# Stored-half scores moved from the Vector engine to ScalarE (Relu) and GpSimd (subtract), with two new semaphores and a reordered ELU Exp

A Trainium2 kernel in raw Bass, reviewed for correctness before it was run.

## The reference

~~~python
import numpy as np
import jax
import jax.numpy as jnp
def _softmax(x, axis=-1):
    return jax.nn.softmax(x, axis=axis)
def _gelu(x):
    return jax.nn.gelu(x, approximate=True)
def _silu(x):
    return jax.nn.silu(x)
def _sigmoid(x):
    return jax.nn.sigmoid(x)
def _layernorm(x, axis=-1, eps=1e-5):
    m = jnp.mean(x, axis=axis, keepdims=True)
    v = jnp.var(x, axis=axis, keepdims=True)
    return (x - m) / jnp.sqrt(v + eps)
def _scatter_add(tgt, idx, src, axis=0):
    return tgt.at[idx].add(src)
def _segment_sum(src, seg, n):
    return jax.ops.segment_sum(src, seg, n)
kernel_name = 'mk_adj_preln_d1_adj_256_011546'
def setup_inputs(seed: int = 0):
    np.random.seed(seed)
    _w = jnp.asarray
    def _rec_inputs():
        import jax
        import jax.numpy as jnp
        _gk = jax.random.key(seed)
        x = -0.0005207 + 1.001 * jax.random.normal(jax.random.fold_in(_gk, 1), (8, 2048, 256), jnp.float32)
        _a = jax.random.bernoulli(jax.random.fold_in(_gk, 2), 0.00195312, (8, 2048, 2048))
        adj = _a.astype(jnp.int32)
        return x, adj
    x, adj = _rec_inputs()
    def _L0_gnn_setup():
        import jax, jax.numpy as jnp
        import numpy as np
        ALPHA = 0.2
        MASK_FILL = -9000000000000000.0
        key = jax.random.key(seed)
        k1, k2, k3, k4 = jax.random.split(key, 4)
        bs, N, fin, fout = (4, 2048, 256, 256)
        h = jax.random.normal(k1, (bs, N, fin), dtype=jnp.float32)
        attn_mask = jax.random.randint(k2, (bs, N, N), 0, 2, dtype=jnp.int32)
        W = jax.random.normal(k3, (fin, fout), dtype=jnp.float32) * 0.0884
        a = jax.random.normal(k4, (2 * fout, 1), dtype=jnp.float32) * 0.105
        return {'h': h, 'attn_mask': attn_mask, 'W': W, 'a': a}
    _L0_gnn_all = _L0_gnn_setup()
    _L0_gnn_in = {k: v for k, v in _L0_gnn_all.items() if k in ('W', 'a', )}
    del _L0_gnn_all
    return {
        "x": x,
        "adj": adj,
        "L0_gnn_W": _L0_gnn_in["W"],
        "L0_gnn_a": _L0_gnn_in["a"],
    }
def reference(x, adj, L0_gnn_W, L0_gnn_a):
    import jax
    import jax.numpy as jnp
    def _L0_gnn_ref(h, attn_mask, W, a):
        import jax, jax.numpy as jnp
        import numpy as np
        ALPHA = 0.2
        MASK_FILL = -9000000000000000.0
        fout = W.shape[1]
        Wh = jnp.einsum('bnf,fo->bno', h, W)
        a1 = a[:fout, 0]
        a2 = a[fout:, 0]
        f1 = Wh @ a1
        f2 = Wh @ a2
        e = f1[:, :, None] + f2[:, None, :]
        e = jnp.where(e >= 0, e, ALPHA * e)
        attention = jnp.where(attn_mask > 0, e, MASK_FILL)
        attention = jax.nn.softmax(attention, axis=1)
        h_prime = jnp.einsum('bij,bjo->bio', attention, Wh)
        return jax.nn.elu(h_prime)
    h = jnp.maximum(_layernorm(x, axis=-1), 0.0)
    x = x + _L0_gnn_ref(h, adj, L0_gnn_W, L0_gnn_a)
    return x
_drawn_inputs = setup_inputs
def setup_inputs(seed=0):
    import zlib
    import numpy as np
    out = dict(_drawn_inputs(seed))
    spreads = {}
    factors = {}
    for name, (base, spread) in spreads.items():
        noise = np.random.default_rng([zlib.crc32(name.encode()), seed]).standard_normal(out[name].shape)
        drawn = base * np.exp(spread * noise) if base else spread * noise
        out[name] = jnp.asarray(drawn.astype(out[name].dtype))
    for name, factor in factors.items():
        out[name] = (out[name] * factor).astype(out[name].dtype)
    return out
~~~

## The kernel before

This version passed the check below.

~~~python
from contextlib import ExitStack
from math import log
import concourse.bass as bass
from concourse import mybir
ALU = mybir.AluOpType
ACT = mybir.ActivationFunctionType
AX_X = mybir.AxisListType.X
F32 = mybir.dt.float32
F16 = mybir.dt.float16
BF16 = mybir.dt.bfloat16
I32 = mybir.dt.int32
ABSMAX = bass.bass_isa.ReduceOp.absmax
P = 128
ALPHA = 0.2
EPS = 1e-5
NOT_AN_EDGE = 2.0 ** 56
P_BITS = 14
W_TOP = 16.0
def graph_attention(nc, x, adj, W, a, out):
    B, N, F = x.shape
    FO = W.shape[1]
    C = N // P
    HALF = N // 2
    NB = HALF // P
    G = C // 2
    KC = F // P
    FW = FO + 2
    R = 4
    assert F == FO == 256 and C == 16 and NB == 8 and G == 8
    with ExitStack() as ctx:
        def sb(name, shape, dt):
            return ctx.enter_context(nc.sbuf_tensor(name, shape, dt))
        def psum(name, shape, dt):
            return ctx.enter_context(nc.psum_tensor(name, shape, dt))
        def sem(name):
            return ctx.enter_context(nc.semaphore(name))
        raw = sb("raw", [P, 2, C, P], I32)
        neg = sb("neg", [P, 2, C, P], BF16)
        f1_row = sb("f1_row", [P, N], F32)
        f1_row_leaky = sb("f1_row_leaky", [P, N], F32)
        prob = sb("prob", [P, 2, N], F32)
        direct = sb("direct", [P, 2, 2, HALF], F16)
        stored = sb("stored", [P, 2, G, 2, HALF], F16)
        wh = sb("wh", [P, C, FO], F32)
        v = sb("v", [P, C, 2, FO], F16)
        part = sb("part", [P, NB, FO], F32)
        z_direct = sb("z_direct", [P, NB, FO], F32)
        z_st = sb("z_st", [P, R, FO], F32)
        elu = sb("elu", [P, R, FO], F32)
        x_in = sb("x_in", [P, 2, F], F32)
        y = sb("y_st", [P, R, FO], F32)
        xn = sb("xn", [P, 2, F], F32)
        h_t = sb("h_t", [P, 2, 2, KC, P], F16)
        f12 = sb("f12", [P, C, 2], F32)
        f1_rest = sb("f1_rest", [P, 2, C], F32)
        f1_cols = sb("f1_cols", [P, 3, C], BF16)
        f1_parts = sb("f1_parts", [3 * C, P], BF16)
        pick = sb("pick", [3 * C, C, P], BF16)
        ident = sb("ident", [P, P], F32)
        ident_b = sb("ident_b", [P, P], BF16)
        w_flat, w_abs, a_flat, a_abs = (prob[:, 0, i * 512:(i + 1) * 512] for i in range(4))
        w_nat = w_flat.rearrange("p (k o) -> p k o", k=KC)
        a_row = a_flat.rearrange("p (s o) -> p s o", s=2)
        w_cat = prob[:, 1, 0:KC * FW].rearrange("p (k o) -> p k o", k=KC)
        w_hi = sb("w_hi", [P, KC, FW], F16)
        w_lo = sb("w_lo", [P, KC, FW], F16)
        tops = sb("tops", [P, 8], F32)
        stats = sb("stats", [P, 2, 6], F32)
        mv = sb("mv", [P, 2, 2], F32)
        var_eps = sb("var_eps", [P, 2], F32)
        rstd = sb("rstd", [P, 2], F32)
        minus_half = sb("minus_half", [P, 1], F32)
        top = sb("top", [P, 2, 2], F32)
        shift = sb("shift", [P, 2], F32)
        total = sb("total", [P, 2], F32)
        inv_total = sb("inv_total", [P, 2], F32)
        acc = psum("acc", [P, NB, FO], F32)
        acc_st = psum("acc_st", [P, 512], F32)
        tp = psum("tp", [P, 2, 512], F32)
        pre = psum("pre", [P, 512], F32)
        tp_b = [tp[:, h, :].bitcast(BF16) for h in range(2)]
        raw_in = [sem(f"raw_in{i}") for i in range(2)]
        x_in_s = [sem(f"x_in_s{i}") for i in range(2)]
        x_res_in = [sem(f"x_res_in{i}") for i in range(R)]
        y_out = [sem(f"y_out{i}") for i in range(R)]
        w_in = sem("w_in")
        ident_0 = sem("ident_0")
        ident_f = sem("ident_f")
        ident_ready = sem("ident_ready")
        pick_ready = sem("pick_ready")
        const_ready = sem("const_ready")
        set_v = sem("set_v")
        w_max = sem("w_max")
        w_max_all = sem("w_max_all")
        w_ready = sem("w_ready")
        neg_ready = sem("neg_ready")
        tp_ready = sem("tp_ready")
        half_ready = sem("half_ready")
        row_scores = sem("row_scores")
        shift_ready = sem("shift_ready")
        prob_ready = sem("prob_ready")
        hi_direct = sem("hi_direct")
        hi_stored = sem("hi_stored")
        lo_direct = sem("lo_direct")
        lo_stored = sem("lo_stored")
        inv_ready = sem("inv_ready")
        v_hi = sem("v_hi")
        v_ready = sem("v_ready")
        direct_done = sem("direct_done")
        stored_done = sem("stored_done")
        part_ready = sem("part_ready")
        z_stored = sem("z_stored")
        z_direct_ready = sem("z_direct_ready")
        z_relu = sem("z_relu")
        z_exp = sem("z_exp")
        elu_ready = sem("elu_ready")
        y_ready = sem("y_ready")
        stats_s = sem("stats_s")
        mv_s = sem("mv_s")
        var_s = sem("var_s")
        rstd_s = sem("rstd_s")
        xn_ready = sem("xn_ready")
        xt_ready = sem("xt_ready")
        ht_hi = sem("ht_hi")
        ht_ready = sem("ht_ready")
        wh_ps = sem("wh_ps")
        f_ready = sem("f_ready")
        wh_ready = sem("wh_ready")
        f1_chain = sem("f1_chain")
        f1_tp = sem("f1_tp")
        f1_parts_ready = sem("f1_parts_ready")
        f1_piece = sem("f1_piece")
        f1_row_ready = sem("f1_row_ready")
        f1_scaled = sem("f1_scaled")
        passed_dve = sem("passed_dve")
        passed_pe = sem("passed_pe")
        passed_sp = sem("passed_sp")
        k_out = tops[:, 5:6]
        k_f = tops[:, 6:7]
        LAST = B * C - 1
        def walk(eng, step):
            for j in range(-1, C):
                step(-1, j, -C + j)
            for j in range(C - 1):
                step(0, j, j)
            with eng.Fori(1, B - 1) as b:
                for j in range(-1, C - 1):
                    step(b, j, C + j)
            for j in range(-1, C):
                step(B - 1, j, LAST + 1 - C + j)
            for j in range(C):
                step(B, j, LAST + 1 + j)
        def chunk(s):
            return 0 <= s <= LAST
        def wait(eng, sem, count):
            if not isinstance(count, int) or count > 0:
                eng.wait_ge(sem, count)
        BEGUN = {**{q + 1: [q] for q in range(7)}, 8: [7, 8], 9: [9, 10], 10: [11], 11: [12], 12: [13], 13: [14, 15]}
        def begun(j, s):
            return BEGUN.get(j, []) if s >= C else []
        def output_rows(b, i):
            r = (NB + i if i < NB else i - NB) * P
            return b - 1, slice(r, r + P)
        def h_prime(i):
            return z_st[:, i % R, :] if i < NB else z_direct[:, i - NB, :]
        block = ctx.enter_context(nc.Block())
        @block.sync
        def _(sp):
            sp.dma_start(w_nat, W.rearrange("(k p) o -> p k o", p=P)).then_inc(w_in, 16)
            sp.dma_start(a_flat,
                         a.rearrange("o one -> one o").to_broadcast([P, 2 * FO])).then_inc(w_in, 16)
            def step(b, j, s):
                t = C * b + j
                if chunk(s + 17):
                    wait(sp, xn_ready, t + 16)
                    c = j + 17
                    sp.dma_start(x_in[:, c % 2, :], x[b + c // C, c % C * P:(c % C + 1) * P, :]
                                 ).then_inc(x_in_s[c % 2], 16)
                if chunk(s + 2):
                    wait(sp, neg_ready, t + 1)
                    c = j + 2
                    sp.dma_start(raw[:, c % 2], adj[b + c // C].rearrange("(c p) j -> p c j", p=P)[
                        :, :, c % C * P:(c % C + 1) * P]).then_inc(raw_in[c % 2], 16)
                for i in begun(j, s):
                    if i >= R:
                        sp.wait_ge(y_out[i % R], 16 * (R * (b - 1) + i // R))
                        sp.sem_inc(passed_sp, 1)
                    bo, rows = output_rows(b, i)
                    sp.dma_start(y[:, i % R, :], x[bo, rows, :]).then_inc(x_res_in[i % R], 16)
                for i in begun(j - 1, s):
                    sp.wait_ge(y_ready, C * (b - 1) + i + 1)
                    bo, rows = output_rows(b, i)
                    sp.dma_start(out[bo, rows, :], y[:, i % R, :]).then_inc(y_out[i % R], 16)
                if s >= C and j == C - 2:
                    for i in range(R):
                        sp.wait_ge(y_out[i], 16 * R * b)
                    sp.sem_inc(passed_sp, 1)
            walk(sp, step)
            for i in range(R):
                sp.wait_ge(y_out[i], 16 * R * B)
        @block.tensor
        def _(pe):
            def step(b, j, s):
                t = C * b + j
                def make_wh():
                    pe.wait_ge(ht_ready, t + 16)
                    if s == -15:
                        pe.wait_ge(w_ready, 1)
                    h = h_t[:, (j + 15) % 2]
                    terms = [(h_hilo, w, k) for h_hilo, w in ((0, w_hi), (0, w_lo), (1, w_hi)) for k in range(KC)]
                    for m, (part_h, w, k) in enumerate(terms):
                        last = nc.tensor.matmul(pre[:, 0:FW], h[:, part_h, k, :], w[:, k, :],
                                                start=(m == 0), stop=(m == len(terms) - 1))
                    last.then_inc(wh_ps, 1)
                if chunk(s + 15) and j == 0:
                    make_wh()
                if j == 0 and chunk(s):
                    pe.wait_ge(f1_chain, 5 * (b + 1))
                    wait(pe, half_ready, 2 * t)
                    if s == 0:
                        pe.wait_ge(pick_ready, 1)
                    pe.wait_ge(ident_ready, 1)
                    pe.sem_inc(passed_pe, 1)
                    nc.tensor.transpose(tp_b[0][0:3 * C, 0:P], f1_cols[:].rearrange("p s c -> p (s c)"),
                                        ident_b[:]).then_inc(f1_tp, 1)
                    pe.wait_ge(f1_parts_ready, b + 1)
                    for piece in range(4):
                        if piece >= 2:
                            pe.wait_ge(f1_scaled, 4 * b + piece - 1)
                        for m in range(4):
                            last = nc.tensor.matmul(tp[:, piece % 2, m * P:(m + 1) * P], pick[:, 4 * piece + m, :],
                                                    f1_parts[:], start=True, stop=True)
                        last.then_inc(f1_piece, 1)
                if chunk(s):
                    pe.wait_ge(neg_ready, t + 1)
                    if s == 0:
                        pe.wait_ge(ident_ready, 1)
                    for h in range(2):
                        wait(pe, half_ready, 2 * (t - 1) + h + 1)
                        if j == 0:
                            pe.wait_ge(f1_scaled, 4 * b + 3 + h)
                        for m in range(NB):
                            last = nc.tensor.transpose(tp_b[h][:, m * P:(m + 1) * P], neg[:, j % 2, h * NB + m, :],
                                                       ident_b[:])
                        last.then_inc(tp_ready, 1)
                if G <= s - 1 <= LAST + G:
                    ju = (j - 1) % C
                    q = ju % G
                    group = (ju // G + 1) % 2
                    pe.wait_ge(lo_stored, t - 1 - q)
                    if s - 1 > G:
                        if 1 <= ju <= G:
                            pe.wait_ge(z_stored, G * (b + (j - 1) // C - 1) + ju)
                        elif ju == 0:
                            pe.wait_ge(part_ready, G * (b + (j - 1) // C))
                        else:
                            pe.wait_ge(part_ready, G * (b + (j - 1) // C) + ju - G)
                    for c in range(G):
                        p_st = stored[:, group, c]
                        v_c = v[:, group * G + c]
                        rows = slice(q * P, (q + 1) * P)
                        nc.tensor.matmul(acc_st[:, 0:FO], p_st[:, 0, rows], v_c[:, 0, :], start=(c == 0), stop=False)
                        nc.tensor.matmul(acc_st[:, 0:FO], p_st[:, 0, rows], v_c[:, 1, :], start=False, stop=False)
                        last = nc.tensor.matmul(acc_st[:, 0:FO], p_st[:, 1, rows], v_c[:, 0, :], start=False,
                                                stop=(c == G - 1))
                    last.then_inc(stored_done, 1)
                if chunk(s + 15) and j != 0:
                    make_wh()
                if chunk(s - 1):
                    ju = (j - 1) % C
                    pe.wait_ge(lo_direct, t)
                    pe.wait_ge(v_ready, t)
                    if ju == 0:
                        wait(pe, z_direct_ready, b + (j - 1) // C)
                    p_d = direct[:, ju % 2]
                    for m in range(NB):
                        rows = slice(m * P, (m + 1) * P)
                        nc.tensor.matmul(acc[:, m, :], p_d[:, 0, rows], v[:, ju, 0, :],
                                         start=(ju == 0 and m % 2 == 0), stop=False, skip_group_check=True)
                        nc.tensor.matmul(acc[:, m, :], p_d[:, 0, rows], v[:, ju, 1, :],
                                         start=False, stop=False, skip_group_check=True)
                        last = nc.tensor.matmul(acc[:, m, :], p_d[:, 1, rows], v[:, ju, 0, :],
                                                start=False, stop=(ju == C - 1), skip_group_check=True)
                    last.then_inc(direct_done, 1)
                if chunk(s + 16):
                    pe.wait_ge(xn_ready, t + 17)
                    wait(pe, wh_ready, t + 16)
                    if s == -16:
                        pe.wait_ge(ident_f, 1)
                    for k in range(KC):
                        last = nc.tensor.transpose(pre[:, k * P:(k + 1) * P], xn[:, j % 2, k * P:(k + 1) * P], ident[:])
                    last.then_inc(xt_ready, 1)
            walk(pe, step)
        @block.scalar
        def _(act):
            def step(b, j, s):
                t = C * b + j
                if chunk(s + 15):
                    act.wait_ge(xt_ready, t + 16)
                    wait(act, wh_ps, t + 14)
                    nc.scalar.activation(h_t[:, (j + 15) % 2, 0].rearrange("p k c -> p (k c)"), pre[:, 0:F], ACT.Relu
                                         ).then_inc(ht_hi, 1)
                for i in begun(j - 1, s):
                    if i >= R:
                        act.wait_ge(y_ready, C * (b - 1) + i - R + 1)
                    if i < NB:
                        act.wait_ge(z_stored, G * (b - 1) + i + 1)
                    nc.scalar.activation(elu[:, i % R, :], h_prime(i), ACT.Relu, scale=-1.0).then_inc(z_relu, 1)
                if j == 0 and chunk(s):
                    for piece in range(4):
                        cols = slice(piece * 512, (piece + 1) * 512)
                        act.wait_ge(f1_piece, 4 * b + piece + 1)
                        nc.scalar.copy(f1_row[:, cols], tp[:, piece % 2, :]).then_inc(f1_row_ready, 1)
                        nc.scalar.mul(f1_row_leaky[:, cols], tp[:, piece % 2, :], ALPHA).then_inc(f1_scaled, 1)
                if chunk(s):
                    act.wait_ge(half_ready, 2 * t + 2)
                    act.wait_ge(shift_ready, t + 1)
                    wait(act, inv_ready, t - 1)
                    nc.scalar.activation(prob[:, j % 2, :], prob[:, j % 2, :], ACT.Exp, scale=-1.0,
                                         bias=shift[:, j % 2:j % 2 + 1],
                                         accum_out=total[:, j % 2:j % 2 + 1]).then_inc(prob_ready, 1)
                if chunk(s):
                    act.wait_ge(prob_ready, t + 1)
                    wait(act, direct_done, t - 1)
                    nc.scalar.copy(direct[:, j % 2, 0, :], prob[:, j % 2, 0:HALF]).then_inc(hi_direct, 1)
                    if j % G == 0:
                        wait(act, stored_done, t - G)
                    nc.scalar.copy(stored[:, j % C // G, j % G, 0, :], prob[:, j % 2, HALF:N]).then_inc(hi_stored, 1)
                if chunk(s + 15):
                    act.wait_ge(wh_ps, t + 16)
                    act.wait_ge(f_ready, t + 16)
                    wait(act, v_ready, t)
                    nc.scalar.activation(wh[:, (j + 15) % C, :], pre[:, 0:FO], ACT.Copy, scale=2.0 ** P_BITS
                                         ).then_inc(wh_ready, 1)
                if j == 1 and s >= C:
                    act.wait_ge(direct_done, C * b)
                    nc.scalar.activation(z_direct[:].rearrange("p m o -> p (m o)"), acc[:].rearrange("p m o -> p (m o)"),
                                         ACT.Copy, scale=k_out).then_inc(z_direct_ready, 1)
                if chunk(s - 1) and s - 1 >= G and (j - 1) % C >= G:
                    act.wait_ge(stored_done, t - G)
                    nc.scalar.activation(part[:, (j - 1) % G, :], acc_st[:, 0:FO], ACT.Copy, scale=k_out
                                         ).then_inc(part_ready, 1)
                for i in begun(j - 1, s):
                    act.wait_ge(z_relu, C * (b - 1) + i + 1)
                    nc.scalar.activation(elu[:, i % R, :], elu[:, i % R, :], ACT.Exp, scale=-1.0).then_inc(z_exp, 1)
            walk(act, step)
        @block.vector
        def _(dve):
            links = [0]
            def link(ins):
                links[0] += 1
                ins.then_inc(set_v, 1)
                dve.wait_ge(set_v, links[0])
            dve.wait_ge(w_in, 32)
            nc.vector.scalar_tensor_tensor(out=w_abs, in0=w_flat, scalar=-1.0, in1=w_flat, op0=ALU.mult,
                                           op1=ALU.max)
            link(nc.vector.scalar_tensor_tensor(out=a_abs, in0=a_flat, scalar=-1.0, in1=a_flat, op0=ALU.mult,
                                                op1=ALU.max))
            nc.vector.reduce_max(tops[:, 0:1], w_abs, AX_X).then_inc(w_max, 1)
            link(nc.vector.reduce_max(tops[:, 1:2], a_abs, AX_X))
            dve.wait_ge(w_max_all, 1)
            link(nc.vector.tensor_scalar(tops[:, 2:3], tops[:, 1:2], 1e-30, None, ALU.max))
            link(nc.vector.tensor_scalar(tops[:, 3:4], tops[:, 7:8], 1e-30, None, ALU.max))
            link(nc.vector.reciprocal(tops[:, 0:2], tops[:, 2:4]))
            link(nc.vector.tensor_scalar(tops[:, 4:5], tops[:, 1:2], W_TOP, None, ALU.mult))
            link(nc.vector.tensor_scalar(tops[:, 5:6], tops[:, 3:4], 2.0 ** -P_BITS / W_TOP, None, ALU.mult))
            link(nc.vector.tensor_scalar(tops[:, 6:7], tops[:, 3:4], tops[:, 2:3], None, ALU.mult))
            link(nc.vector.tensor_scalar(tops[:, 6:7], tops[:, 6:7], -1.0 / W_TOP, None, ALU.mult))
            link(nc.vector.tensor_scalar(a_flat, a_flat, tops[:, 0:1], None, ALU.mult))
            link(nc.vector.tensor_scalar(w_cat[:, :, 0:FO], w_nat, tops[:, 4:5], None, ALU.mult))
            for k in range(KC):
                for side in range(2):
                    link(nc.vector.tensor_tensor(w_abs[:, 0:FO], w_cat[:, k, 0:FO], a_row[:, side, :], ALU.mult))
                    link(nc.vector.reduce_sum(w_cat[:, k, FO + side:FO + side + 1], w_abs[:, 0:FO], AX_X))
            link(nc.vector.tensor_scalar(w_cat[:, :, FO + 1:FW], w_cat[:, :, FO + 1:FW], 1.0 - ALPHA, None, ALU.mult))
            link(nc.vector.tensor_copy(w_hi[:], w_cat))
            nc.vector.tensor_tensor(w_lo[:], w_cat, w_hi[:], ALU.subtract).then_inc(w_ready, 1)
            def step(b, j, s):
                t = C * b + j
                def take_f():
                    dve.wait_ge(wh_ps, t + 16)
                    nc.vector.tensor_scalar(f12[:, (j + 15) % C, :], pre[:, FO:FW], k_f, None, ALU.mult
                                            ).then_inc(f_ready, 1)
                def split_h():
                    dve.wait_ge(ht_hi, t + 16)
                    nc.vector.scalar_tensor_tensor(out=h_t[:, (j + 15) % 2, 1].rearrange("p k c -> p (k c)"), in0=pre[:, 0:F],
                                                   scalar=0.0, in1=h_t[:, (j + 15) % 2, 0].rearrange("p k c -> p (k c)"),
                                                   op0=ALU.max, op1=ALU.subtract).then_inc(ht_ready, 1)
                if j == 0 and chunk(s + 15):
                    split_h()
                if j == 0 and chunk(s):
                    take_f()
                    dve.wait_ge(f_ready, t + 16)
                    f1 = f12[:, :, 0]
                    nc.vector.tensor_copy(f1_cols[:, 0, :], f1).then_inc(f1_chain, 1)
                    dve.wait_ge(f1_chain, 5 * b + 1)
                    nc.vector.tensor_tensor(f1_rest[:, 0, :], f1, f1_cols[:, 0, :], ALU.subtract).then_inc(f1_chain, 1)
                    dve.wait_ge(f1_chain, 5 * b + 2)
                    nc.vector.tensor_copy(f1_cols[:, 1, :], f1_rest[:, 0, :]).then_inc(f1_chain, 1)
                    dve.wait_ge(f1_chain, 5 * b + 3)
                    nc.vector.tensor_tensor(f1_rest[:, 1, :], f1_rest[:, 0, :], f1_cols[:, 1, :], ALU.subtract
                                            ).then_inc(f1_chain, 1)
                    dve.wait_ge(f1_chain, 5 * b + 4)
                    nc.vector.tensor_copy(f1_cols[:, 2, :], f1_rest[:, 1, :]).then_inc(f1_chain, 1)
                    dve.wait_ge(f1_tp, b + 1)
                    nc.vector.tensor_copy(f1_parts[:], tp_b[0][0:3 * C, 0:P]).then_inc(f1_parts_ready, 1)
                if chunk(s):
                    if j == 0:
                        dve.wait_ge(f1_scaled, 4 * (b + 1))
                    wait(dve, lo_stored, t - 1)
                    nc.vector.scalar_tensor_tensor(out=prob[:, j % 2, :], in0=f1_row[:], scalar=f12[:, j % C, 1:2],
                                                   in1=f1_row_leaky[:], op0=ALU.add, op1=ALU.min
                                                   ).then_inc(row_scores, 1)
                if chunk(s + 15) and j != 0:
                    split_h()
                if chunk(s):
                    dve.wait_ge(row_scores, t + 1)
                    for h in range(2):
                        half = slice(h * HALF, (h + 1) * HALF)
                        dve.wait_ge(tp_ready, 2 * t + h + 1)
                        dve.sem_inc(passed_dve, 1)
                        nc.vector.tensor_tensor_reduce(
                            out=prob[:, j % 2, half], in0=tp_b[h], in1=prob[:, j % 2, half], scale=1.0, scalar=3.0e38,
                            op0=ALU.add, op1=ALU.min, accum_out=top[:, j % 2, h:h + 1]).then_inc(half_ready, 1)
                    dve.wait_ge(half_ready, 2 * t + 2)
                    nc.vector.tensor_scalar(shift[:, j % 2:j % 2 + 1], top[:, j % 2, 0:1], top[:, j % 2, 1:2],
                                            P_BITS * log(2.0), ALU.min, ALU.add).then_inc(shift_ready, 1)
                if chunk(s - 1):
                    dve.wait_ge(prob_ready, t)
                    ju = (j - 1) % C
                    nc.vector.reciprocal(inv_total[:, ju % 2:ju % 2 + 1], total[:, ju % 2:ju % 2 + 1]
                                         ).then_inc(inv_ready, 1)
                    dve.wait_ge(inv_ready, t)
                    dve.wait_ge(wh_ready, t)
                    if ju % G == 0:
                        wait(dve, stored_done, t - 1 - G)
                    inv = inv_total[:, ju % 2:ju % 2 + 1]
                    nc.vector.tensor_scalar(v[:, ju, 0, :], wh[:, ju, :], inv, None, ALU.mult).then_inc(v_hi, 1)
                    dve.wait_ge(v_hi, t)
                    nc.vector.scalar_tensor_tensor(out=v[:, ju, 1, :], in0=wh[:, ju, :], scalar=inv,
                                                   in1=v[:, ju, 0, :], op0=ALU.mult, op1=ALU.subtract
                                                   ).then_inc(v_ready, 1)
                if chunk(s + 15) and j != 0:
                    take_f()
                c = j + 17
                if chunk(s + 17):
                    dve.wait_ge(x_in_s[c % 2], 16 * (C // 2 * b + c // 2 + 1))
                    wait(dve, rstd_s, t + 16)
                    nc.vector.bn_stats(stats[:, c % 2, :], x_in[:, c % 2, :]).then_inc(stats_s, 1)
                    dve.wait_ge(stats_s, t + 18)
                    dve.sem_inc(passed_dve, 1)
                    nc.vector.bn_aggr(mv[:, c % 2, :], stats[:, c % 2, :]).then_inc(mv_s, 1)
                    dve.wait_ge(mv_s, t + 18)
                    nc.vector.tensor_scalar(var_eps[:, c % 2:c % 2 + 1], mv[:, c % 2, 1:2], EPS, None, ALU.add
                                            ).then_inc(var_s, 1)
                if chunk(s + 1):
                    j1 = j + 1
                    dve.wait_ge(raw_in[j1 % 2], 16 * (C // 2 * b + j1 // 2 + 1))
                    wait(dve, tp_ready, 2 * t)
                    nc.vector.tensor_scalar(neg[:, j1 % 2], raw[:, j1 % 2], 0.0, NOT_AN_EDGE, ALU.is_le, ALU.mult
                                            ).then_inc(neg_ready, 1)
                if chunk(s + 17):
                    dve.wait_ge(rstd_s, t + 18)
                    wait(dve, xt_ready, t + 16)
                    nc.vector.tensor_scalar(xn[:, c % 2, :], x_in[:, c % 2, :], mv[:, c % 2, 0:1],
                                            rstd[:, c % 2:c % 2 + 1], ALU.subtract, ALU.mult).then_inc(xn_ready, 1)
                for i in begun(j, s):
                    if i < NB:
                        dve.wait_ge(stored_done, t - G)
                        dve.wait_ge(part_ready, G * (b - 1) + i + 1)
                        nc.vector.scalar_tensor_tensor(out=z_st[:, i % R, :], in0=acc_st[:, 0:FO], scalar=k_out,
                                                       in1=part[:, i, :], op0=ALU.mult, op1=ALU.add
                                                       ).then_inc(z_stored, 1)
                for i in begun(j - 1, s):
                    dve.wait_ge(z_exp, C * (b - 1) + i + 1)
                    nc.vector.scalar_tensor_tensor(out=elu[:, i % R, :], in0=elu[:, i % R, :], scalar=-1.0,
                                                   in1=h_prime(i), op0=ALU.add, op1=ALU.max).then_inc(elu_ready, 1)
            walk(dve, step)
        @block.gpsimd
        def _(pool):
            nc.gpsimd.memset(ident[:], 0.0).then_inc(ident_0, 1)
            nc.gpsimd.memset(pick[:], 0.0).then_inc(ident_0, 1)
            nc.gpsimd.memset(minus_half[:], -0.5).then_inc(const_ready, 1)
            pool.wait_ge(ident_0, 2)
            nc.gpsimd.affine_select(out=ident[:], in_=ident[:], compare_op=ALU.not_equal, fill=1.0, base=0,
                                    pattern=[[-1, P]], channel_multiplier=1).then_inc(ident_f, 1)
            for third in range(3):
                pool.wait_ge(ident_0, 2 + third)
                last = nc.gpsimd.affine_select(out=pick[:], in_=pick[:], compare_op=ALU.not_equal, fill=1.0,
                                               base=-C * third, pattern=[[-1, C], [0, P]], channel_multiplier=1)
                last.then_inc(ident_0 if third < 2 else pick_ready, 1)
            pool.wait_ge(ident_f, 1)
            nc.gpsimd.tensor_copy(ident_b[:], ident[:]).then_inc(ident_ready, 1)
            pool.wait_ge(w_max, 1)
            nc.gpsimd.partition_all_reduce(tops[:, 7:8], tops[:, 0:1], P, ABSMAX).then_inc(w_max_all, 1)
            pool.wait_ge(const_ready, 1)
            def step(b, j, s):
                t = C * b + j
                c = j + 17
                if chunk(s + 17):
                    pool.wait_ge(var_s, t + 18)
                    wait(pool, xn_ready, t + 16)
                    nc.gpsimd.tensor_tensor(rstd[:, c % 2:c % 2 + 1], var_eps[:, c % 2:c % 2 + 1], minus_half[:],
                                            ALU.pow).then_inc(rstd_s, 1)
                if chunk(s):
                    pool.wait_ge(hi_direct, t + 1)
                    wait(pool, direct_done, t - 1)
                    nc.gpsimd.tensor_tensor(direct[:, j % 2, 1, :], prob[:, j % 2, 0:HALF], direct[:, j % 2, 0, :],
                                            ALU.subtract).then_inc(lo_direct, 1)
                    st = stored[:, j % C // G, j % G]
                    pool.wait_ge(hi_stored, t + 1)
                    nc.gpsimd.tensor_tensor(st[:, 1, :], prob[:, j % 2, HALF:N], st[:, 0, :], ALU.subtract
                                            ).then_inc(lo_stored, 1)
                for i in begun(j - 1, s):
                    pool.wait_ge(elu_ready, C * (b - 1) + i + 1)
                    pool.wait_ge(x_res_in[i % R], 16 * (R * (b - 1) + i // R + 1))
                    nc.gpsimd.tensor_tensor(y[:, i % R, :], y[:, i % R, :], elu[:, i % R, :], ALU.add
                                            ).then_inc(y_ready, 1)
            walk(pool, step)
def kernel(x, adj, L0_gnn_W, L0_gnn_a):
    import numpy as np
    import concourse.bacc as bacc
    from concourse.bass_utils import run_bass_kernel_spmd
    nc = bacc.Bacc("TRN2", target_bir_lowering=False, num_devices=1)
    arrays, args = {}, []
    for name, value in (("x", x), ("adj", adj), ("W", L0_gnn_W), ("a", L0_gnn_a)):
        value = np.ascontiguousarray(value)
        arrays[f"in_{name}"] = value
        args.append(nc.dram_tensor(f"in_{name}", value.shape, mybir.dt.from_np(value.dtype), kind="ExternalInput").ap())
    y = nc.dram_tensor("out", args[0].shape, F32, kind="ExternalOutput").ap()
    graph_attention(nc, *args, y)
    result = run_bass_kernel_spmd(nc, [arrays], core_ids=[0])
    return result.results[0]["out"]
~~~

## The change

The change takes half of the score work off the Vector engine. For columns `HALF:N` it uses min(A, L) = L − relu(L − A): ScalarE writes `Relu((ALPHA - 1) * f1_row + f12)` into `prob`, and GpSimd then subtracts that from `f1_row_leaky`. The Vector engine keeps the fused add/min for the first half only and waits for `stored_scores` before it masks the second. The sign of the second score column is flipped so that one `f12` value serves as both the ScalarE bias and the Vector subtrahend, and the ELU Exp moves earlier in the ScalarE step.

~~~diff
--- before.py
+++ after.py
@@ -96,8 +96,10 @@
         neg_ready = sem("neg_ready")
         tp_ready = sem("tp_ready")
         half_ready = sem("half_ready")
         row_scores = sem("row_scores")
+        stored_relu = sem("stored_relu")
+        stored_scores = sem("stored_scores")
         shift_ready = sem("shift_ready")
         prob_ready = sem("prob_ready")
         hi_direct = sem("hi_direct")
         hi_stored = sem("hi_stored")
@@ -292,21 +294,32 @@
                     last.then_inc(xt_ready, 1)
             walk(pe, step)
         @block.scalar
         def _(act):
+            def relu_scores(t, j):
+                wait(act, lo_stored, t - 1)
+                nc.scalar.activation(prob[:, j % 2, HALF:N], f1_row[:, HALF:N], ACT.Relu, scale=ALPHA - 1.0,
+                                     bias=f12[:, j % C, 1:2]).then_inc(stored_relu, 1)
             def step(b, j, s):
                 t = C * b + j
                 if chunk(s + 15):
                     act.wait_ge(xt_ready, t + 16)
                     wait(act, wh_ps, t + 14)
                     nc.scalar.activation(h_t[:, (j + 15) % 2, 0].rearrange("p k c -> p (k c)"), pre[:, 0:F], ACT.Relu
                                          ).then_inc(ht_hi, 1)
+                if j == 0 and chunk(s):
+                    for piece in (2, 3):
+                        act.wait_ge(f1_row_ready, 4 * b + piece + 1)
+                    relu_scores(t, j)
                 for i in begun(j - 1, s):
                     if i >= R:
                         act.wait_ge(y_ready, C * (b - 1) + i - R + 1)
                     if i < NB:
                         act.wait_ge(z_stored, G * (b - 1) + i + 1)
                     nc.scalar.activation(elu[:, i % R, :], h_prime(i), ACT.Relu, scale=-1.0).then_inc(z_relu, 1)
+                for i in begun(j - 1, s):
+                    act.wait_ge(z_relu, C * (b - 1) + i + 1)
+                    nc.scalar.activation(elu[:, i % R, :], elu[:, i % R, :], ACT.Exp, scale=-1.0).then_inc(z_exp, 1)
                 if j == 0 and chunk(s):
                     for piece in range(4):
                         cols = slice(piece * 512, (piece + 1) * 512)
                         act.wait_ge(f1_piece, 4 * b + piece + 1)
@@ -325,8 +338,10 @@
                     nc.scalar.copy(direct[:, j % 2, 0, :], prob[:, j % 2, 0:HALF]).then_inc(hi_direct, 1)
                     if j % G == 0:
                         wait(act, stored_done, t - G)
                     nc.scalar.copy(stored[:, j % C // G, j % G, 0, :], prob[:, j % 2, HALF:N]).then_inc(hi_stored, 1)
+                if chunk(s + 1) and (j + 1) % C and s >= 0:
+                    relu_scores(t + 1, j + 1)
                 if chunk(s + 15):
                     act.wait_ge(wh_ps, t + 16)
                     act.wait_ge(f_ready, t + 16)
                     wait(act, v_ready, t)
@@ -339,11 +354,8 @@
                 if chunk(s - 1) and s - 1 >= G and (j - 1) % C >= G:
                     act.wait_ge(stored_done, t - G)
                     nc.scalar.activation(part[:, (j - 1) % G, :], acc_st[:, 0:FO], ACT.Copy, scale=k_out
                                          ).then_inc(part_ready, 1)
-                for i in begun(j - 1, s):
-                    act.wait_ge(z_relu, C * (b - 1) + i + 1)
-                    nc.scalar.activation(elu[:, i % R, :], elu[:, i % R, :], ACT.Exp, scale=-1.0).then_inc(z_exp, 1)
             walk(act, step)
         @block.vector
         def _(dve):
             links = [0]
@@ -371,9 +383,9 @@
             for k in range(KC):
                 for side in range(2):
                     link(nc.vector.tensor_tensor(w_abs[:, 0:FO], w_cat[:, k, 0:FO], a_row[:, side, :], ALU.mult))
                     link(nc.vector.reduce_sum(w_cat[:, k, FO + side:FO + side + 1], w_abs[:, 0:FO], AX_X))
-            link(nc.vector.tensor_scalar(w_cat[:, :, FO + 1:FW], w_cat[:, :, FO + 1:FW], 1.0 - ALPHA, None, ALU.mult))
+            link(nc.vector.tensor_scalar(w_cat[:, :, FO + 1:FW], w_cat[:, :, FO + 1:FW], ALPHA - 1.0, None, ALU.mult))
             link(nc.vector.tensor_copy(w_hi[:], w_cat))
             nc.vector.tensor_tensor(w_lo[:], w_cat, w_hi[:], ALU.subtract).then_inc(w_ready, 1)
             def step(b, j, s):
                 t = C * b + j
@@ -407,18 +419,20 @@
                 if chunk(s):
                     if j == 0:
                         dve.wait_ge(f1_scaled, 4 * (b + 1))
                     wait(dve, lo_stored, t - 1)
-                    nc.vector.scalar_tensor_tensor(out=prob[:, j % 2, :], in0=f1_row[:], scalar=f12[:, j % C, 1:2],
-                                                   in1=f1_row_leaky[:], op0=ALU.add, op1=ALU.min
-                                                   ).then_inc(row_scores, 1)
+                    nc.vector.scalar_tensor_tensor(out=prob[:, j % 2, 0:HALF], in0=f1_row[:, 0:HALF],
+                                                   scalar=f12[:, j % C, 1:2], in1=f1_row_leaky[:, 0:HALF],
+                                                   op0=ALU.subtract, op1=ALU.min).then_inc(row_scores, 1)
                 if chunk(s + 15) and j != 0:
                     split_h()
                 if chunk(s):
                     dve.wait_ge(row_scores, t + 1)
                     for h in range(2):
                         half = slice(h * HALF, (h + 1) * HALF)
                         dve.wait_ge(tp_ready, 2 * t + h + 1)
+                        if h == 1:
+                            dve.wait_ge(stored_scores, t + 1)
                         dve.sem_inc(passed_dve, 1)
                         nc.vector.tensor_tensor_reduce(
                             out=prob[:, j % 2, half], in0=tp_b[h], in1=prob[:, j % 2, half], scale=1.0, scalar=3.0e38,
                             op0=ALU.add, op1=ALU.min, accum_out=top[:, j % 2, h:h + 1]).then_inc(half_ready, 1)
@@ -493,11 +507,18 @@
             nc.gpsimd.tensor_copy(ident_b[:], ident[:]).then_inc(ident_ready, 1)
             pool.wait_ge(w_max, 1)
             nc.gpsimd.partition_all_reduce(tops[:, 7:8], tops[:, 0:1], P, ABSMAX).then_inc(w_max_all, 1)
             pool.wait_ge(const_ready, 1)
+            def score_stored(t, j):
+                pool.wait_ge(stored_relu, t + 1)
+                nc.gpsimd.tensor_tensor(prob[:, j % 2, HALF:N], f1_row_leaky[:, HALF:N], prob[:, j % 2, HALF:N],
+                                        ALU.subtract).then_inc(stored_scores, 1)
             def step(b, j, s):
                 t = C * b + j
                 c = j + 17
+                if j == 0 and chunk(s):
+                    pool.wait_ge(f1_scaled, 4 * (b + 1))
+                    score_stored(t, j)
                 if chunk(s + 17):
                     pool.wait_ge(var_s, t + 18)
                     wait(pool, xn_ready, t + 16)
                     nc.gpsimd.tensor_tensor(rstd[:, c % 2:c % 2 + 1], var_eps[:, c % 2:c % 2 + 1], minus_half[:],
@@ -510,8 +531,10 @@
                     st = stored[:, j % C // G, j % G]
                     pool.wait_ge(hi_stored, t + 1)
                     nc.gpsimd.tensor_tensor(st[:, 1, :], prob[:, j % 2, HALF:N], st[:, 0, :], ALU.subtract
                                             ).then_inc(lo_stored, 1)
+                if chunk(s + 1) and (j + 1) % C and s >= 0:
+                    score_stored(t + 1, j + 1)
                 for i in begun(j - 1, s):
                     pool.wait_ge(elu_ready, C * (b - 1) + i + 1)
                     pool.wait_ge(x_res_in[i % R], 16 * (R * (b - 1) + i // R + 1))
                     nc.gpsimd.tensor_tensor(y[:, i % R, :], y[:, i % R, :], elu[:, i % R, :], ALU.add
~~~

## The check

The check is the build for the chip, then a run in the instruction-level simulator with its race detector on. The run must end, and the outputs must be finite and agree with the reference within bounds. The ways it can end:

A. it passes
B. a data race: two accesses to the same memory (SBUF, PSUM or DRAM) that nothing orders, a PSUM bank conflict among them
C. a semaphore race: a wait that different increments can meet, or an increment or clear that is not ordered with a wait and can change what the wait sees
D. deadlock or hang: instructions wait on each other for ever, whether the build finds the cycle, the simulator stops, or the run times out
E. NaN or inf turns up in an output or on the way
F. wrong values: finite, but they differ from the reference by more than the check allows
G. a read of memory that was never written or still holds another tile's data, or an access out of bounds
H. the build refuses the kernel: no space, an operand or instruction that the hardware rules do not allow, or a check of the builder such as low-precision accumulation
I. the chip stops the program with an error

## The review, before the run

**ScalarE at j == 0 (least trust).** The new block follows the `ht_hi` activation directly:

`for piece in (2, 3): act.wait_ge(f1_row_ready, 4 * b + piece + 1)`, then `relu_scores(t, j)`.

The only increment of `f1_row_ready` in the kernel is `nc.scalar.copy(f1_row[:, cols], tp[:, piece % 2, :]).then_inc(f1_row_ready, 1)`. That copy is on ScalarE too, in the `for piece in range(4)` loop, which still stands further down the same step. The new wait therefore comes ahead of its producers on one in-order instruction stream.

Worked with numbers:
- The steps with b = -1 have s from -17 to -1. `chunk(s)` is false there, so neither the wait nor the copies run.
- At `step(0, 0, 0)` the semaphore is 0 and ScalarE waits for 3. The four copies that would bring it to 4 are behind that wait.
- No other engine increments it and no earlier batch has left a count. Later batches would be short in the same way: 4b increments against a wait for 4b + 3.

The other engines, followed to where they stop:
- ScalarE has issued `ht_hi` number 16, so `split_h`, `make_wh`, `take_f` and the `f1_chain` work finish.
- TensorE transposes `f1_cols`, gets `f1_parts_ready`, and issues pieces 0 and 1, so `f1_piece` is 2. Piece 2 then waits on `f1_scaled` ≥ 1.
- `f1_scaled` comes only from the blocked ScalarE loop.
- VectorE stops at `f1_scaled` ≥ 4, and GpSimd stops at its new `pool.wait_ge(f1_scaled, 4 * (b + 1))`.
- SP runs out of `xn_ready` and `neg_ready`.

Nothing can release this. Two separate waits on values 3 and 4 would be right after the copy loop, where they order a same-engine read after write. Where they stand they cannot be met.

**Other places, checked as if that block stood below the copies:**
- `prob[:, j % 2, HALF:N]` reuse: `wait(act, lo_stored, t - 1)` covers GpSimd's read of chunk t-2. That read itself follows `hi_stored`, so ScalarE's own copy is covered. Safe.
- Relu, then subtract, then mask: `stored_relu` ≥ t+1, then `stored_scores` ≥ t+1 before the h == 1 reduce. The prob Exp waits on `half_ready` ≥ 2t+2. Safe.
- Counts: one `stored_relu` and one `stored_scores` per chunk. The j == 0 block serves chunk 16b. The guard `chunk(s + 1) and (j + 1) % C and s >= 0` serves the other 15. At j = -1 and j = 15 the modulus is zero, so no chunk is done twice.
- `f12` slot reuse: `take_f` at step t overwrites the slot of chunk t-1. VectorE has already waited on `stored_scores` ≥ t, which follows the Relu that read the slot. Safe.
- `f1_row` and `f1_row_leaky` for the next batch: TensorE waits `half_ready` ≥ 2t before the new pieces. That implies `stored_scores` ≥ t, so both halves have been read. Safe.
- GpSimd touches only SBUF here; the bias is a `[P, 1]` fp32 operand. No shape or dtype objection.
- ELU Exp: it still waits on `z_relu`, and VectorE still waits on `z_exp`. Moving it earlier adds no cycle.
- Algebra: `f1_row` is -f1 and `f12[..., 1]` is now +0.8·f2. VectorE gives min(-f1 - 0.8·f2, -0.2·f1). ScalarE gives relu(0.8·f1 + 0.8·f2), and GpSimd gives -0.2·f1 minus that, which is the same value. The missing -0.2·f2 is constant per partition and cancels in the softmax, as before.
- Before s = 0 the only changed work is the factor `ALPHA - 1.0` in the weight setup, with its `link` chain unchanged. No race or bad read arises ahead of the stall.

Chances: A 1%, B 1%, C 1%, D 95%, E 0.5%, F 0.5%, G 0.5%, H 0.5%, I 0%.

Forecast: D

## The result

The version deadlocked.

~~~text
DeadlockException: Deadlock detected!
simulate(): machine quiescent with 22 timeline(s) still parked — deadlock:
  core 0 I-5124: parked on SemWait { wait: SyncWait { sync_type: semaphore, id: 161, ant_name: Some("f1_row_ready"), wait_mode: sem_ge_imm, wait_value: Some(3), wait_reg: None }, receive_overhead_ns: 4 }
  core 0 I-6644: parked on SemWait { wait: SyncWait { sync_type: semaphore, id: 162, ant_name: Some("f1_scaled"), wait_mode: sem_ge_imm, wait_value: Some(4), wait_reg: None }, receive_overhead_ns: 7 }
  core 0 I-6647: parked on DeviceAcquire { device: Engine { engine: DVE, component: WAIT_STAGE }, role: OTHER, parts: DeviceParts { mask: 65535, mode: 0 } }
  core 0 I-8756: parked on SemWait { wait: SyncWait { sync_type: semaphore, id: 162, ant_name: Some("f1_scaled"), wait_mode: sem_ge_imm, wait_value: Some(4), wait_reg: None }, receive_overhead_ns: 8 }
  core 0 I-95: parked on SemWait { wait: SyncWait { sync_type: semaphore, id: 122, ant_name: Some("neg_ready"), wait_mode: sem_ge_imm, wait_value: Some(2), wait_reg: None }, receive_overhead_ns: 0 }
  core 0 I-988: parked on DeviceAcquire { device: Engine { engine: PE, component: WAIT_STAGE }, role: OTHER, parts: DeviceParts { mask: 65535, mode: 0 } }
  core 0 I-988: parked on SemWait { wait: SyncWait { sync_type: semaphore, id: 162, ant_name: Some("f1_scaled"), wait_mode: sem_ge_imm, wait_value: Some(1), wait_reg: None }, receive_overhead_ns: 29 }
  core 0 I-989: parked on DeviceAcquire { device: Engine { engine: PE, component: WAIT_STAGE }, role: OTHER, parts: DeviceParts { mask: 65535, mode: 0 } }
  core 0 I-990: parked on DeviceAcquire { device: Engine { engine: PE, component: WAIT_STAGE }, role: OTHER, parts: DeviceParts { mask: 65535, mode: 0 } }
  core 0 I-991: parked on DeviceAcquire { device: Engine { engine: PE, component: WAIT_STAGE }, role: OTHER, parts: DeviceParts { mask: 65535, mode: 0 } }
  core 0 I-993: parked on DeviceAcquire { device: Engine { engine: PE, component: WAIT_STAGE }, role: OTHER, parts: DeviceParts { mask: 65535, mode: 0 } }
  core 0 I-994: parked on DeviceAcquire { device: Engine { engine: PE, component: WAIT_STAGE }, role: OTHER, parts: DeviceParts { mask: 65535, mode: 0 } }
  core 0 I-995: parked on DeviceAcquire { device: Engine { engine: PE, component: WAIT_STAGE }, role: OTHER, parts: DeviceParts { mask: 65535, mode: 0 } }
  core 0 I-996: parked on DeviceAcquire { device: Engine { engine: PE, component: WAIT_STAGE }, role: OTHER, parts: DeviceParts { mask: 65535, mode: 0 } }
  Core 0: ACT waits for an instruction of its own.
[cut]
~~~

## The repair

A later version passed the same check. Against the failing version:

~~~diff
--- before.py
+++ after.py
@@ -306,10 +306,6 @@
                     wait(act, wh_ps, t + 14)
                     nc.scalar.activation(h_t[:, (j + 15) % 2, 0].rearrange("p k c -> p (k c)"), pre[:, 0:F], ACT.Relu
                                          ).then_inc(ht_hi, 1)
-                if j == 0 and chunk(s):
-                    for piece in (2, 3):
-                        act.wait_ge(f1_row_ready, 4 * b + piece + 1)
-                    relu_scores(t, j)
                 for i in begun(j - 1, s):
                     if i >= R:
                         act.wait_ge(y_ready, C * (b - 1) + i - R + 1)
@@ -325,6 +321,8 @@
                         act.wait_ge(f1_piece, 4 * b + piece + 1)
                         nc.scalar.copy(f1_row[:, cols], tp[:, piece % 2, :]).then_inc(f1_row_ready, 1)
                         nc.scalar.mul(f1_row_leaky[:, cols], tp[:, piece % 2, :], ALPHA).then_inc(f1_scaled, 1)
+                    act.wait_ge(f1_row_ready, 4 * (b + 1))
+                    relu_scores(t, j)
                 if chunk(s):
                     act.wait_ge(half_ready, 2 * t + 2)
                     act.wait_ge(shift_ready, t + 1)
~~~

## Which parts matter

Each of these was run through the same check:

- only the part of the repair at lines 309 to 312 (from `if j == 0 and chunk(s):`) of the failing version: deadlocked, as before
- only the part of the repair at lines 328 to 328 (from `if chunk(s):`) of the failing version: deadlocked, as before

## Why

**The fault.** In the failing version ScalarE waits for increments that only its own later instructions make. In code order within ScalarE's `step`, the waiter comes first, directly after the `ht_hi` activation:

`for piece in (2, 3):`
`act.wait_ge(f1_row_ready, 4 * b + piece + 1)`

The holder stands below it in the same step, under a second `if j == 0 and chunk(s):`:

`nc.scalar.copy(f1_row[:, cols], tp[:, piece % 2, :]).then_inc(f1_row_ready, 1)`

That copy is the only increment of `f1_row_ready` in the kernel. ScalarE runs its stream in order, so the copies cannot start until the wait is met.

**The arithmetic.** Both blocks need `chunk(s)`, so neither runs while b = -1. At step (0, 0, 0) the semaphore is 0 and the first wait, for piece 2, asks for 4·0 + 2 + 1 = 3. This is the tool's `f1_row_ready` park with `wait_value: Some(3)`. The line "ACT waits for an instruction of its own." says the same.

**The other parks follow from it.**
- TensorE fills pieces 0 and 1, then waits for `f1_scaled` at 4·0 + 2 - 1 = 1, the tool's `Some(1)`. Only ScalarE's `mul`, behind the stuck wait, raises `f1_scaled`.
- Two parks want `f1_scaled` at 4. They fit VectorE's and GpSimd's `wait_ge(f1_scaled, 4 * (b + 1))` for b = 0.
- SP wants `neg_ready` at 2. VectorE made the first increment at s = -1. The second stands later in its step 0, behind its `f1_scaled` wait.

**The repair.** It has two hunks, and the runs of parts show that neither is enough alone.
- The hunk at lines 309 to 312 deletes the early block and so removes the unmeetable wait. Alone it still deadlocked. By the code, chunk 16b then has no `relu_scores` call at all, because the other call is guarded by `(j + 1) % C`. GpSimd would wait for `stored_relu` at 1, VectorE for `stored_scores` at 1 before its second reduce, and ScalarE for `half_ready` at 2 ahead of its next `relu_scores`. The tool text of that run is not shown, so this chain rests on the code.
- The hunk at line 328 puts `act.wait_ge(f1_row_ready, 4 * (b + 1))` and `relu_scores(t, j)` after the copy loop. Alone it still deadlocked, since the early wait stays in front.

Together they move the call past its producers. This is a cure: four copies per batch bring the count to exactly 4(b + 1) before the wait, and the wait still orders the Relu's read of `f1_row` after ScalarE's own writes.

Two details of the repair do not bear on the fault. Merging the waits for 3 and 4 into one for 4(b + 1) changes nothing, since the second already implied it. The call also passes the two ELU loops, but `begun(j - 1, s)` is empty at j = 0, so nothing is reordered against them.

The rest of the change is untouched by the repair and passed with it: the flipped sign of the `w_cat` column, the VectorE subtract, GpSimd's `score_stored`, the moved Exp and the remaining `relu_scores` call.

## On a chip

Yes, this would hang a chip: ScalarE would wait on a semaphore value that only its own later instructions can produce, and the other engines would stop behind it. This rests on the code's order and on the Trainium skill's "Debugging Trainium Hangs", which lists an unsatisfiable set of semaphore waits as a cause of hangs; no chip run is shown.

## The review in hindsight

The review was right in both letter and cause. The deciding step was to look up every increment of `f1_row_ready`, find a single one, on ScalarE itself, and compare its position with the new wait. It then put in the first real values, 0 held against 3 wanted, and followed TensorE to `f1_scaled` ≥ 1 and VectorE and GpSimd to ≥ 4. The tool printed waits for these values: one for 3, one for 1 and two for 4.

Its remark that the waits "would be right after the copy loop" is what the repair does. The places it closed as if the block stood there hold up in so far as the repaired version passed with the race detector on.

One small inaccuracy: "SP runs out of `xn_ready` and `neg_ready`". At t = 1 SP first asks for `xn_ready` ≥ 17, and VectorE reaches 17 in the step with s = -1, where its count is t + 18. So `xn_ready` is met, and SP parks on `neg_ready` ≥ 2 alone, as the tool shows.

## What to carry to other kernels

When a change adds a wait or moves work within one engine's stream, list every instruction that increments that semaphore. If all of them are on the waiting engine, check that they stand above the wait in the stream, using the first trip's real values. When a misplaced block is deleted, check that its own increments are made somewhere else: here, removing the early call without placing it again deadlocked too.
